# Regrouped final-stage sums of the RK4 step: part of the work moved between GpSimd and VectorE, with a new semaphore set

A Trainium2 kernel in raw Bass, reviewed for correctness before it was run.

## The reference

~~~python
import numpy as np
import jax
import jax.numpy as jnp
def _softmax(x, axis=-1):
    return jax.nn.softmax(x, axis=axis)
def _gelu(x):
    return jax.nn.gelu(x, approximate=True)
def _silu(x):
    return jax.nn.silu(x)
def _sigmoid(x):
    return jax.nn.sigmoid(x)
def _layernorm(x, axis=-1, eps=1e-05):
    m = jnp.mean(x, axis=axis, keepdims=True)
    v = jnp.var(x, axis=axis, keepdims=True)
    return (x - m) / jnp.sqrt(v + eps)
def _scatter_add(tgt, idx, src, axis=0):
    return tgt.at[idx].add(src)
def _segment_sum(src, seg, n):
    return jax.ops.segment_sum(src, seg, n)
kernel_name = 'mk_cond_resid_d1_seqx_r4_2e2794'
def setup_inputs(seed: int=0):
    np.random.seed(seed)
    _w = jnp.asarray
    def _rec_inputs():
        import jax
        import jax.numpy as jnp
        _rk = jax.random.key(seed)
        x = 8.748e-05 + 1 * jax.random.normal(jax.random.fold_in(_rk, 1), (16, 256, 512), jnp.float32)
        _lenS = 256 - jax.random.randint(jax.random.fold_in(_rk, 7), (16,), 0, max(1, 256 // 4) + 1, jnp.int32)
        _lenS2 = 256 - jax.random.randint(jax.random.fold_in(_rk, 8), (16,), 0, max(1, 256 // 4) + 1, jnp.int32)
        cond_2048 = -9.80646e-05 + 1.00041 * jax.random.normal(jax.random.fold_in(_rk, 11), (16, 512), jnp.float32)
        return (x, cond_2048)
    x, cond_2048 = _rec_inputs()
    def _L0_cond_setup():
        import jax, jax.numpy as jnp
        import numpy as np
        DT = 0.01
        EPSILON = 0.08
        ALPHA = 0.7
        BETA = 0.8
        CLAMP = 20.0
        B, T, N = (64, 128, 512)
        def _derivative(q, p, drive, coupling, bias):
            i_couple = jnp.tanh(q) @ coupling.T
            dq = q - q ** 3 / 3.0 - p + drive + i_couple + bias
            dp = EPSILON * (q + ALPHA - BETA * p)
            return (dq, dp)
        def _rk4_step(q, p, drive, coupling, bias):
            dq1, dp1 = _derivative(q, p, drive, coupling, bias)
            dq2, dp2 = _derivative(q + 0.5 * DT * dq1, p + 0.5 * DT * dp1, drive, coupling, bias)
            dq3, dp3 = _derivative(q + 0.5 * DT * dq2, p + 0.5 * DT * dp2, drive, coupling, bias)
            dq4, dp4 = _derivative(q + DT * dq3, p + DT * dp3, drive, coupling, bias)
            q_next = q + DT / 6.0 * (dq1 + 2 * dq2 + 2 * dq3 + dq4)
            p_next = p + DT / 6.0 * (dp1 + 2 * dp2 + 2 * dp3 + dp4)
            q_next = jnp.clip(q_next, -CLAMP, CLAMP)
            p_next = jnp.clip(p_next, -CLAMP, CLAMP)
            return (q_next, p_next)
        key = jax.random.key(seed)
        k1, k2, k3, k4 = jax.random.split(key, 4)
        return {'q0': jax.random.normal(k1, (B, N), dtype=jnp.float32), 'p0': jax.random.normal(k2, (B, N), dtype=jnp.float32), 'input_drive_seq': jax.random.normal(k3, (B, T, N), dtype=jnp.float32), 'coupling': jax.random.normal(k4, (N, N), dtype=jnp.float32) * 0.01, 'bias': jnp.zeros((N,), dtype=jnp.float32)}
    _L0_cond_all = _L0_cond_setup()
    _L0_cond_in = {k: v for k, v in _L0_cond_all.items() if k in ('coupling', 'bias')}
    del _L0_cond_all
    return {'x': x, 'cond_2048': cond_2048, 'L0_cond_coupling': _L0_cond_in['coupling'], 'L0_cond_bias': _L0_cond_in['bias']}
def reference(x, cond_2048, L0_cond_coupling, L0_cond_bias):
    import jax
    import jax.numpy as jnp
    def _L0_cond_ref(q0, p0, input_drive_seq, coupling, bias):
        import jax, jax.numpy as jnp
        import numpy as np
        DT = 0.01
        EPSILON = 0.08
        ALPHA = 0.7
        BETA = 0.8
        CLAMP = 20.0
        B, T, N = (64, 128, 512)
        def _derivative(q, p, drive, coupling, bias):
            i_couple = jnp.tanh(q) @ coupling.T
            dq = q - q ** 3 / 3.0 - p + drive + i_couple + bias
            dp = EPSILON * (q + ALPHA - BETA * p)
            return (dq, dp)
        def _rk4_step(q, p, drive, coupling, bias):
            dq1, dp1 = _derivative(q, p, drive, coupling, bias)
            dq2, dp2 = _derivative(q + 0.5 * DT * dq1, p + 0.5 * DT * dp1, drive, coupling, bias)
            dq3, dp3 = _derivative(q + 0.5 * DT * dq2, p + 0.5 * DT * dp2, drive, coupling, bias)
            dq4, dp4 = _derivative(q + DT * dq3, p + DT * dp3, drive, coupling, bias)
            q_next = q + DT / 6.0 * (dq1 + 2 * dq2 + 2 * dq3 + dq4)
            p_next = p + DT / 6.0 * (dp1 + 2 * dp2 + 2 * dp3 + dp4)
            q_next = jnp.clip(q_next, -CLAMP, CLAMP)
            p_next = jnp.clip(p_next, -CLAMP, CLAMP)
            return (q_next, p_next)
        drive_tbn = jnp.swapaxes(input_drive_seq, 0, 1)
        def scan_fn(carry, drive):
            q, p = carry
            q, p = _rk4_step(q, p, drive, coupling, bias)
            return ((q, p), q)
        (_, _), q_trace_tbn = jax.lax.scan(scan_fn, (q0, p0), drive_tbn)
        return jnp.swapaxes(q_trace_tbn, 0, 1)
    x = x + _L0_cond_ref(cond_2048, cond_2048, x, L0_cond_coupling, L0_cond_bias)
    return x
_drawn_inputs = setup_inputs
def setup_inputs(seed=0):
    import zlib
    import numpy as np
    out = dict(_drawn_inputs(seed))
    spreads = {'L0_cond_bias': (0.0, 0.1)}
    factors = {}
    for name, (base, spread) in spreads.items():
        noise = np.random.default_rng([zlib.crc32(name.encode()), seed]).standard_normal(out[name].shape)
        drawn = base * np.exp(spread * noise) if base else spread * noise
        out[name] = jnp.asarray(drawn.astype(out[name].dtype))
    for name, factor in factors.items():
        out[name] = (out[name] * factor).astype(out[name].dtype)
    return out
~~~

## The kernel before

This version passed the check below.

~~~python
import concourse.bass as bass
from concourse import mybir
from contextlib import ExitStack
fp32 = mybir.dt.float32
fp16 = mybir.dt.float16
u32 = mybir.dt.uint32
ALU = mybir.AluOpType
ACT = mybir.ActivationFunctionType
AX = mybir.AxisListType
DT, EPSILON, ALPHA, BETA, CLAMP = 0.01, 0.08, 0.7, 0.8, 20.0
LO = 2048.0
H3 = [0.5 * DT, DT, DT / 6]
H_OF = [0, 0, 1, 2]
G_TIMES = [H3[m] / H3[0] for m in H_OF]
def build(nc, x, cond, coupling, bias, out):
    B, T, N = x.shape
    P = 128
    J = N // P
    F = J * B
    K = 4
    CH = 4
    NCH = T // CH
    ROWS = B * CH
    SG = K * CH
    x_chunks = x.rearrange("b (c t) n -> c b t n", t=CH)
    out_chunks = out.rearrange("b (c t) (h jj n) -> c jj b t h n", t=CH, jj=2, n=P)
    ctx = ExitStack()
    with ctx:
        def sb(name, shape, dt=fp32):
            return ctx.enter_context(nc.sbuf_tensor(name, shape, dt))
        def bank(name):
            return ctx.enter_context(nc.psum_tensor(name, [P, 512], fp32))
        def sem(name):
            return ctx.enter_context(nc.semaphore(name))
        ident = sb("ident", [P, P])
        c_nat = sb("c_nat", [P, J, N])
        w_scaled = sb("w_scaled", [P, N])
        w_rest = sb("w_rest", [P, N])
        w_hi = sb("w_hi", [P, J, N], fp16)
        w_lo = sb("w_lo", [P, J, N], fp16)
        c_top = sb("c_top", [P, 4])
        inv_s = sb("inv_s", [P, 1])
        s_up = sb("s_up", [P, 1])
        scales = sb("scales", [P, 4])
        bounds = sb("bounds", [P, 2])
        cond_nat = sb("cond_nat", [B, N])
        bias_nat = sb("bias_nat", [J, P])
        bias3 = sb("bias3", [P, 3, F])
        x_nat = sb("x_nat", [ROWS, N])
        x_t = sb("x_t", [P, CH, F])
        x3 = sb("x3", [P, 3, F])
        drive3 = sb("drive3", [P, 3, F])
        y_t = sb("y_t", [P, F * CH])
        y_nat = sb("y_nat", [P, J // 2, P])
        q_in = sb("q_in", [P, K, F])
        q0 = sb("q0", [P, F])
        p_in = sb("p_in", [P, K, F])
        p_new = sb("p_new", [P, F])
        t_hilo = sb("t_hilo", [P, J, 2, B], fp16)
        t_full = sb("t_full", [P, F])
        spare = sb("spare", [P, 1])
        t_lo_top = sb("t_lo_top", [P, 2])
        q_sq = sb("q_sq", [P, F])
        cubic = sb("cubic", [P, F])
        q_drive3 = sb("q_drive3", [P, 3, F])
        base = sb("base", [P, K, F])
        pre = sb("pre", [P, K, F])
        part = sb("part", [P, F])
        leak = sb("leak", [P, K, F])
        alpha3 = sb("alpha3", [P, 3, F])
        p_off = sb("p_off", [P, 2, F])
        base_last = sb("base_last", [P, F])
        dq = sb("dq", [P, 3, F])
        dq_twice = sb("dq_twice", [P, F])
        dq_sum2 = sb("dq_sum2", [P, F])
        dq_sum = sb("dq_sum", [P, F])
        leak_twice = sb("leak_twice", [P, 2, F])
        leak_sum = sb("leak_sum", [P, 4, F])
        q_true = sb("q_true", [P, F])
        g_banks = [bank(f"g_ps{i}") for i in range(4)]
        g_ps = [[g_banks[2 * odd + h][:, 0:F].rearrange("p (j part b) -> p j part b", j=J // 2, part=2)
                 for h in range(2)] for odd in range(2)]
        wt_ps = g_banks[0:2]
        x_ps = bank("x_ps")[:, 0:F * CH]
        y_ps = bank("y_ps")[:, 0:J // 2 * P].rearrange("p (h n) -> p h n", n=P)
        setup_ps = bank("setup_ps")[:, 0:F + J]
        ident_zeroed, ident_ready = sem("ident_zeroed"), sem("ident_ready")
        coupling_in, cond_in, bias_in = sem("coupling_in"), sem("cond_in"), sem("bias_in")
        top_of_rows, top_of_all, setup_chain = sem("top_of_rows"), sem("top_of_all"), sem("setup_chain")
        weights_turned, weights_taken = sem("weights_turned"), sem("weights_taken")
        setup_turned, bias_ready, scales_ready = sem("setup_turned"), sem("bias_ready"), sem("scales_ready")
        x_in, x_turned = sem("x_in"), sem("x_turned")
        y_turned, y_out_ready, y_stored = sem("y_turned"), sem("y_out_ready"), sem("y_stored")
        x_next, drive_ready, q_clipped, p_clipped = sem("x_next"), sem("drive_ready"), sem("q_clipped"), sem("p_clipped")
        p_off_ready, q_drive_ready, q_unscaled = sem("p_off_ready"), sem("q_drive_ready"), sem("q_unscaled")
        y_done, sum_chain, sums_ready = sem("y_done"), sem("sum_chain"), sem("sums_ready")
        step_sum, p_summed = sem("step_sum"), sem("p_summed")
        leak_ready, sq_ready, cubic_ready, pre_ready = (sem("leak_ready"), sem("sq_ready"), sem("cubic_ready"),
                                                        sem("pre_ready"))
        q_ready, th_hi, th_full, th_lo = ([sem(f"{name}{h}") for h in range(2)]
                                          for name in ("q_ready", "th_hi", "th_full", "th_lo"))
        coupled, part_ready = ([sem(f"{name}{h}") for h in range(2)] for name in ("coupled", "part_ready"))
        HJ, HF = J // 2, F // 2
        def half(t, h):
            return t[:, h * HF:(h + 1) * HF].rearrange("p (j b) -> p j b", j=HJ)
        def over_chunks(eng, body):
            body(0, True, False)
            with eng.Fori(1, NCH - 1) as i:
                body(i, False, False)
            body(NCH - 1, False, True)
        block = ctx.enter_context(nc.Block())
        @block.sync
        def _(sp):
            sp.dma_start(c_nat[:, :, :], coupling.rearrange("(j p) m -> p j m", p=P)).then_inc(coupling_in, 16)
            sp.dma_start(cond_nat[:, :], cond).then_inc(cond_in, 16)
            sp.dma_start(bias_nat[:, :], bias.rearrange("(j p) -> j p", p=P)).then_inc(bias_in, 16)
            sp.dma_start(x_nat[:, :], x_chunks[0]).then_inc(x_in, 16)
            def chunk(i, first, last):
                if not last:
                    sp.wait_ge(x_turned, i + 1)
                if not first:
                    store(i - 1)
                    sp.wait_ge(y_stored, 32 * i)
                if not last:
                    sp.dma_start(x_nat[:, :], x_chunks[i + 1]).then_inc(x_in, 16)
            def store(c):
                sp.wait_ge(y_out_ready, c + 1)
                for jj in range(2):
                    sp.dma_start(out_chunks[c, jj], y_nat[jj * ROWS:(jj + 1) * ROWS, :, :]).then_inc(y_stored, 16)
            over_chunks(sp, chunk)
            store(NCH - 1)
            sp.wait_ge(y_stored, 32 * NCH)
        @block.tensor
        def _(pe):
            pe.wait_ge(ident_ready, 1)
            pe.wait_ge(cond_in, 16)
            for j in range(J):
                pe.transpose(setup_ps[:, j * B:(j + 1) * B], cond_nat[:, j * P:(j + 1) * P], ident[0:B, 0:B])
            pe.wait_ge(bias_in, 16)
            pe.transpose(setup_ps[:, F:F + J], bias_nat[:, :], ident[0:J, 0:J]).then_inc(setup_turned, 1)
            pe.wait_ge(coupling_in, 16)
            for k in range(J):
                if k >= 2:
                    pe.wait_ge(weights_taken, k - 1)
                for j in range(J):
                    last = pe.transpose(wt_ps[k % 2][:, j * P:(j + 1) * P], c_nat[:, j, k * P:(k + 1) * P], ident[:, :])
                last.then_inc(weights_turned, 1)
            def turn_x(c):
                for j in range(J):
                    last = pe.transpose(x_ps[:, j * ROWS:(j + 1) * ROWS], x_nat[:, j * P:(j + 1) * P],
                                        ident[0:ROWS, 0:ROWS])
                last.then_inc(x_turned, 1)
            def turn_y(c):
                pe.wait_ge(y_done, CH * (c + 1))
                for h in range(J // 2):
                    last = pe.transpose(y_ps[:, h, :], y_t[:, h * P:(h + 1) * P], ident[:, :])
                last.then_inc(y_turned, 1)
            pe.wait_ge(x_in, 16)
            turn_x(0)
            pe.wait_ge(weights_taken, J)
            def block_products(odd, j, k, w, out_cols, t_cols, start=False, stop=False):
                return pe.matmul(g_ps[odd][j // HJ][:, j % HJ, out_cols, :], w[:, k, j * P:(j + 1) * P], t_hilo[:, k, t_cols, :],
                                 start=start, stop=stop, skip_group_check=True)
            def couple(n, odd):
                for h in range(2):
                    pe.wait_ge(th_hi[h], n + 1)
                    for j in range(J):
                        for k in range(h * HJ, (h + 1) * HJ):
                            block_products(odd, j, k, w_lo, 1, 0, start=(j % HJ == 0 and k == 0))
                for jh in range(2):
                    for h in range(2):
                        if jh == 0:
                            pe.wait_ge(th_lo[h], n + 1)
                        for j in range(jh * HJ, (jh + 1) * HJ):
                            for k in range(h * HJ, (h + 1) * HJ):
                                last = block_products(odd, j, k, w_hi, slice(0, 2), slice(0, 2), stop=(k == J - 1))
                    last.then_inc(coupled[jh], 1)
            def chunk(i, first, last):
                for s in range(CH):
                    for k in range(K):
                        if s == CH - 1 and k == 1 and not last:
                            pe.wait_ge(th_hi[0], SG * i + K * s + k + 1)
                            pe.wait_ge(x_in, 16 * (i + 2))
                        couple(SG * i + K * s + k, k % 2)
                        if s == 0 and k == 2 and not first:
                            turn_y(i - 1)
                        if s == CH - 1 and k == 1 and not last:
                            turn_x(i + 1)
            over_chunks(pe, chunk)
            turn_y(NCH - 1)
        @block.scalar
        def _(act):
            act.preload_act_table(ACT.Tanh)
            act.wait_ge(scales_ready, 1)
            scale_regs = []
            for m in range(4):
                reg = act.alloc_register(f"scale{m}")
                act.reg_load(reg, scales[0:1, m:m + 1].bitcast(u32))
                scale_regs.append(reg)
            one_over_s, s_h = scale_regs[0], scale_regs[1:]
            def take_x(step, s):
                src = x_ps[:, s:F * CH:CH]
                act.copy(x_t[:, s, :], src)
                for m in range(3):
                    last = act.activation(x3[:, m, :], src, ACT.Copy, scale=s_h[m])
                last.then_inc(x_next, 1)
            act.wait_ge(x_turned, 1)
            take_x(0, 0)
            def tanh_parts(n, k, step):
                for h in range(2):
                    act.wait_ge(q_ready[h], n + 1)
                    act.activation(t_hilo[:, h * HJ:(h + 1) * HJ, 0, :], half(q_in[:, k, :], h), ACT.Tanh,
                                   scale=one_over_s).then_inc(th_hi[h], 1)
                    act.activation(t_full[:, h * HF:(h + 1) * HF], q_in[:, k, h * HF:(h + 1) * HF], ACT.Tanh,
                                   scale=one_over_s).then_inc(th_full[h], 1)
                if k == 0:
                    act.wait_ge(q_clipped, step + 1)
                act.activation(q_sq[:, :], q0[:, :] if k == 0 else q_in[:, k, :], ACT.Square,
                               scale=one_over_s).then_inc(sq_ready, 1)
                if k == 0:
                    act.activation(q_true[:, :], q0[:, :], ACT.Copy, scale=one_over_s).then_inc(q_unscaled, 1)
            def chunk(i, first, last):
                for s in range(CH):
                    for k in range(K):
                        step = CH * i + s
                        tanh_parts(SG * i + K * s + k, k, step)
                        if k == 2 and not (last and s == CH - 1):
                            act.wait_ge(drive_ready, step + 1)
                            if s == CH - 1:
                                act.wait_ge(x_turned, i + 2)
                            take_x(step + 1, (s + 1) % CH)
                        if s == 0 and k == 3 and not first:
                            take_y(i - 1)
            def take_y(c):
                act.wait_ge(y_turned, c + 1)
                act.copy(y_nat[:, :, :], y_ps[:, :, :]).then_inc(y_out_ready, 1)
            over_chunks(act, chunk)
            act.wait_ge(y_stored, 32 * (NCH - 1))
            act.wait_ge(q_clipped, T + 1)
            act.activation(q_true[:, :], q0[:, :], ACT.Copy, scale=one_over_s).then_inc(q_unscaled, 1)
            take_y(NCH - 1)
        LINKS = 10
        @block.gpsimd
        def _(pool):
            nc.gpsimd.memset(ident[:, :], 0.0).then_inc(ident_zeroed, 1)
            pool.wait_ge(ident_zeroed, 1)
            nc.gpsimd.affine_select(out=ident[:, :], in_=ident[:, :], compare_op=ALU.not_equal, fill=1.0, base=0,
                                    pattern=[[-1, P]], channel_multiplier=1).then_inc(ident_ready, 1)
            pool.wait_ge(top_of_rows, 1)
            nc.gpsimd.partition_all_reduce(c_top[:, 3:4], c_top[:, 2:3], P, bass.bass_isa.ReduceOp.max).then_inc(top_of_all, 1)
            pool.wait_ge(bias_ready, 1)
            def add_bias(step):
                pool.wait_ge(x_next, step + 1)
                pool.tensor_tensor(drive3[:, :, :], x3[:, :, :], bias3[:, :, :], ALU.add).then_inc(drive_ready, 1)
            add_bias(0)
            def finish_step(step, s):
                pool.wait_ge(q_unscaled, step + 2)
                pool.tensor_tensor(y_t[:, s:F * CH:CH], q_true[:, :], x_t[:, s, :], ALU.add).then_inc(y_done, 1)
            def chunk(i, first, last):
                for s in range(CH):
                    step = CH * i + s
                    n = SG * i + K * s
                    links = [0]
                    def link(ins):
                        links[0] += 1
                        ins.then_inc(sum_chain, 1)
                        return LINKS * step + links[0]
                    def add(dst, a, b):
                        return pool.tensor_tensor(dst, a, b, ALU.add)
                    pool.wait_ge(p_clipped, step + 1)
                    add(p_off[:, :, :], p_in[:, 0, :].unsqueeze(1).broadcast_to([P, 2, F]),
                        alpha3[:, 0:2, :]).then_inc(p_off_ready, 1)
                    pool.wait_ge(q_clipped, step + 1)
                    pool.wait_ge(drive_ready, step + 1)
                    add(q_drive3[:, :, :], drive3[:, :, :],
                        q0[:, :].unsqueeze(1).broadcast_to([P, 3, F])).then_inc(q_drive_ready, 1)
                    pool.wait_ge(leak_ready, n + 1)
                    l0 = link(add(leak_sum[:, 0, :], leak[:, 0, :], alpha3[:, 2, :]))
                    if not (first and s == 0):
                        finish_step(step - 1, (s - 1) % CH)
                    pool.wait_ge(leak_ready, n + 2)
                    d0 = link(pool.tensor_tensor(dq[:, 0, :], q_in[:, 1, :], q0[:, :], ALU.subtract))
                    l1 = link(add(leak_twice[:, 0, :], leak[:, 1, :], leak[:, 1, :]))
                    pool.wait_ge(sum_chain, l1)
                    l2 = link(add(leak_sum[:, 1, :], leak_twice[:, 0, :], leak_sum[:, 0, :]))
                    pool.wait_ge(leak_ready, n + 3)
                    d1 = link(pool.tensor_tensor(dq[:, 1, :], q_in[:, 2, :], q0[:, :], ALU.subtract))
                    l3 = link(add(leak_twice[:, 1, :], leak[:, 2, :], leak[:, 2, :]))
                    pool.wait_ge(sum_chain, l3)
                    link(add(dq_twice[:, :], dq[:, 1, :], dq[:, 1, :]))
                    d2 = link(add(leak_sum[:, 2, :], leak_twice[:, 1, :], leak_sum[:, 1, :]))
                    pool.wait_ge(sum_chain, d2)
                    link(add(dq_sum2[:, :], dq_twice[:, :], dq[:, 0, :]))
                    if not (last and s == CH - 1):
                        add_bias(step + 1)
                    pool.wait_ge(leak_ready, n + 4)
                    d3 = link(pool.tensor_tensor(dq[:, 2, :], q_in[:, 3, :], q0[:, :], ALU.subtract))
                    add(leak_sum[:, 3, :], leak[:, 3, :], leak_sum[:, 2, :])
                    pool.wait_ge(sum_chain, d3)
                    add(dq_sum[:, :], dq_sum2[:, :], dq[:, 2, :]).then_inc(sums_ready, 1)
                    assert links[0] == LINKS
            over_chunks(pool, chunk)
            finish_step(T - 1, CH - 1)
        @block.vector
        def _(dve):
            links = [0]
            def link(ins):
                links[0] += 1
                ins.then_inc(setup_chain, 1)
                dve.wait_ge(setup_chain, links[0])
            dve.wait_ge(coupling_in, 16)
            link(dve.tensor_reduce(c_top[:, 0:1], c_nat[:, :, :], AX.XY, ALU.max))
            link(dve.tensor_reduce(c_top[:, 1:2], c_nat[:, :, :], AX.XY, ALU.min))
            dve.scalar_tensor_tensor(c_top[:, 2:3], c_top[:, 1:2], -1.0, c_top[:, 0:1], ALU.mult,
                                     ALU.max).then_inc(top_of_rows, 1)
            dve.wait_ge(top_of_all, 1)
            link(dve.tensor_scalar(inv_s[:, :], c_top[:, 3:4], H3[0], 2.0 ** -60, ALU.mult, ALU.max))
            link(dve.tensor_scalar(s_up[:, :].bitcast(u32), inv_s[:, :].bitcast(u32), 0x7F800000, None, ALU.bitwise_and))
            link(dve.tensor_scalar(inv_s[:, :], s_up[:, :], 2.0 ** -14, None, ALU.mult))
            link(dve.reciprocal(s_up[:, :], inv_s[:, :]))
            for m in range(3):
                link(dve.tensor_scalar(scales[:, 1 + m:2 + m], s_up[:, :], H3[m], None, ALU.mult))
            link(dve.tensor_scalar(bounds[:, 0:1], s_up[:, :], CLAMP, None, ALU.mult))
            link(dve.tensor_scalar(bounds[:, 1:2], s_up[:, :], -CLAMP, None, ALU.mult))
            dve.tensor_copy(scales[:, 0:1], inv_s[:, :]).then_inc(scales_ready, 1)
            dve.wait_ge(setup_turned, 1)
            for m in range(3):
                bias_cols = setup_ps[:, F:F + J].unsqueeze(2).broadcast_to([P, J, B])
                link(dve.tensor_scalar(bias3[:, m, :].rearrange("p (j b) -> p j b", j=J), bias_cols, scales[:, 1 + m:2 + m], None,
                                       ALU.mult))
            for m, a in enumerate((H3[0] * EPSILON * ALPHA, H3[1] * EPSILON * ALPHA, 6 * ALPHA)):
                link(dve.memset(part[:, :], a))
                link(dve.tensor_scalar(alpha3[:, m, :], part[:, :], s_up[:, 0:1], None, ALU.mult))
            dve.tensor_scalar(p_in[:, 0, :], setup_ps[:, 0:F], s_up[:, 0:1], None, ALU.mult).then_inc(p_clipped, 1)
            dve.tensor_scalar(q_in[:, 0, :], setup_ps[:, 0:F], s_up[:, 0:1], None, ALU.mult).then_inc(bias_ready, 1)
            for k in range(J):
                dve.wait_ge(weights_turned, k + 1)
                link(dve.tensor_scalar(w_scaled[:, :], wt_ps[k % 2][:, :], H3[0], s_up[:, 0:1], ALU.mult, ALU.mult))
                link(dve.tensor_copy(w_hi[:, k, :], w_scaled[:, :]))
                link(dve.scalar_tensor_tensor(w_rest[:, :], w_hi[:, k, :], -1.0, w_scaled[:, :], ALU.mult, ALU.add))
                dve.tensor_scalar(w_lo[:, k, :], w_rest[:, :], LO, None, ALU.mult).then_inc(weights_taken, 1)
                dve.wait_ge(weights_taken, k + 1)
            for h in range(2):
                dve.sem_inc(q_ready[h], 1)
            def clip_q(n):
                dve.wait_ge(q_ready[1], n + 1)
                dve.tensor_scalar(q0[:, :], q_in[:, 0, :], bounds[:, 0:1], bounds[:, 1:2], ALU.min,
                                  ALU.max).then_inc(q_clipped, 1)
            def split_tanh(h):
                dve.tensor_tensor_reduce(t_hilo[:, h * HJ:(h + 1) * HJ, 1, :], half(t_full, h),
                                         t_hilo[:, h * HJ:(h + 1) * HJ, 0, :], LO, 0.0, ALU.subtract, ALU.max,
                                         t_lo_top[:, h:h + 1]).then_inc(th_lo[h], 1)
            def take_leak(k, q):
                dve.scalar_tensor_tensor(leak[:, k, :], p_in[:, k, :], -BETA, q, ALU.mult,
                                         ALU.add).then_inc(leak_ready, 1)
            def next_p(k):
                return dve.scalar_tensor_tensor(p_in[:, k + 1, :], leak[:, k, :], H3[H_OF[k]] * EPSILON,
                                                p_off[:, H_OF[k], :], ALU.mult, ALU.add)
            def less_p(k):
                dve.scalar_tensor_tensor(base[:, k, :], p_in[:, k, :], -H3[H_OF[k]], q_drive3[:, H_OF[k], :],
                                         ALU.mult, ALU.add)
            def take_cubic(n, q):
                dve.wait_ge(sq_ready, n + 1)
                dve.scalar_tensor_tensor(cubic[:, :], q_sq[:, :], -3.0, q, ALU.add, ALU.mult).then_inc(cubic_ready, 1)
            def take_pre(k, base_k):
                dve.scalar_tensor_tensor(pre[:, k, :], cubic[:, :], -H3[H_OF[k]] / 3.0, base_k, ALU.mult,
                                         ALU.add).then_inc(pre_ready, 1)
            def ahead(n, k, step):
                q = q0[:, :] if k == 0 else q_in[:, k, :]
                if k == 0:
                    clip_q(n)
                dve.wait_ge(th_full[0], n + 1)
                if k == 0:
                    dve.wait_ge(q_clipped, step + 1)
                else:
                    dve.wait_ge(q_ready[1], n + 1)
                take_leak(k, q)
                split_tanh(0)
                dve.wait_ge(th_full[1], n + 1)
                if k == 0:
                    dve.memset(spare[:, :], 0.0)
                else:
                    less_p(k)
                split_tanh(1)
                if k == 0:
                    dve.wait_ge(q_drive_ready, step + 1)
                    less_p(0)
                if k < K - 1:
                    dve.wait_ge(leak_ready, n + 1)
                    next_p(k)
                    take_cubic(n, q)
                    dve.wait_ge(cubic_ready, n + 1)
                    take_pre(k, base[:, k, :])
                else:
                    take_cubic(n, q)
                    dve.wait_ge(sums_ready, step + 1)
                    dve.wait_ge(th_lo[1], n + 1)
                    dve.scalar_tensor_tensor(base_last[:, :], dq_sum[:, :], 1.0 / 3.0, base[:, 3, :], ALU.mult,
                                             ALU.add).then_inc(step_sum, 1)
                    dve.scalar_tensor_tensor(p_new[:, :], leak_sum[:, 3, :], DT * EPSILON / 6.0, p_in[:, 0, :],
                                             ALU.mult, ALU.add).then_inc(p_summed, 1)
                    dve.wait_ge(step_sum, step + 1)
                    take_pre(3, base_last[:, :])
                    dve.wait_ge(p_summed, step + 1)
                    dve.tensor_scalar(p_in[:, 0, :], p_new[:, :], bounds[:, 0:1], bounds[:, 1:2], ALU.min,
                                      ALU.max).then_inc(p_clipped, 1)
            def close(n, k):
                for h in range(2):
                    dve.wait_ge(coupled[h], n + 1)
                    if h == 0:
                        dve.wait_ge(pre_ready, n + 1)
                    dve.scalar_tensor_tensor(half(part, h), g_ps[k % 2][h][:, :, 1, :], G_TIMES[k] / LO,
                                             half(pre[:, k, :], h), ALU.mult, ALU.add).then_inc(part_ready[h], 1)
                for h in range(2):
                    dve.wait_ge(part_ready[h], n + 1)
                    dve.scalar_tensor_tensor(half(q_in[:, (k + 1) % K, :], h), g_ps[k % 2][h][:, :, 0, :], G_TIMES[k],
                                             half(part, h), ALU.mult, ALU.add).then_inc(q_ready[h], 1)
            ahead(0, 0, 0)
            def chunk(i, first, last):
                for s in range(CH):
                    for k in range(K):
                        n = SG * i + K * s + k
                        step = CH * i + s
                        close(n, k)
                        if k < K - 1:
                            ahead(n + 1, k + 1, step)
                        elif not (last and s == CH - 1):
                            ahead(n + 1, 0, step + 1)
            over_chunks(dve, chunk)
            clip_q(K * T)
_INS = ["x", "cond_2048", "L0_cond_coupling", "L0_cond_bias"]
def kernel(**inputs):
    import numpy as _np
    import concourse.bacc as _bacc
    from concourse import mybir as _mybir
    from concourse.bass_utils import run_bass_kernel_spmd as _run
    nc = _bacc.Bacc("TRN2", target_bir_lowering=False, num_devices=1)
    arrays, args = {}, []
    for name in _INS:
        a = _np.ascontiguousarray(inputs[name])
        arrays[f"in_{name}"] = a
        args.append(nc.dram_tensor(f"in_{name}", a.shape, _mybir.dt.from_np(a.dtype), kind="ExternalInput").ap())
    shape = tuple(inputs["x"].shape)
    args.append(nc.dram_tensor("out_0", shape, _mybir.dt.float32, kind="ExternalOutput").ap())
    build(nc, *args)
    r = _run(nc, [arrays], core_ids=[0])
    return r.results[0]["out_0"]
~~~

## The change

The change shortens VectorE's waits at the ends of each Runge-Kutta step. GpSimd now folds the first two stage increments, weighted by the constant tile `thirds`, into `q_last` while stage 3 is still being computed, so VectorE only adds `q_in[:, 3, :] / 3` at the end. At stage 0, VectorE computes `slope0` from the drive and p before q is clipped, so it no longer waits there for `q_drive3`. The leak sum gets its own semaphore, p is finished after `pre` is released, and each half's tanh wait is carried by a small memset into `spare`.

~~~diff
--- before.py
+++ after.py
@@ -57,9 +57,9 @@
         p_in = sb("p_in", [P, K, F])
         p_new = sb("p_new", [P, F])
         t_hilo = sb("t_hilo", [P, J, 2, B], fp16)
         t_full = sb("t_full", [P, F])
-        spare = sb("spare", [P, 1])
+        spare = sb("spare", [P, 2])
         t_lo_top = sb("t_lo_top", [P, 2])
         q_sq = sb("q_sq", [P, F])
         cubic = sb("cubic", [P, F])
         q_drive3 = sb("q_drive3", [P, 3, F])
@@ -69,12 +69,15 @@
         leak = sb("leak", [P, K, F])
         alpha3 = sb("alpha3", [P, 3, F])
         p_off = sb("p_off", [P, 2, F])
         base_last = sb("base_last", [P, F])
-        dq = sb("dq", [P, 3, F])
-        dq_twice = sb("dq_twice", [P, F])
-        dq_sum2 = sb("dq_sum2", [P, F])
-        dq_sum = sb("dq_sum", [P, F])
+        slope0 = sb("slope0", [P, F])
+        dq = sb("dq", [P, 2, F])
+        dq_less = sb("dq_less", [P, F])
+        dq_part = sb("dq_part", [P, 2, F])
+        q_middle = sb("q_middle", [P, F])
+        q_last = sb("q_last", [P, F])
+        thirds = sb("thirds", [P, 2, F])
         leak_twice = sb("leak_twice", [P, 2, F])
         leak_sum = sb("leak_sum", [P, 4, F])
         q_true = sb("q_true", [P, F])
         g_banks = [bank(f"g_ps{i}") for i in range(4)]
@@ -92,10 +95,11 @@
         x_in, x_turned = sem("x_in"), sem("x_turned")
         y_turned, y_out_ready, y_stored = sem("y_turned"), sem("y_out_ready"), sem("y_stored")
         x_next, drive_ready, q_clipped, p_clipped = sem("x_next"), sem("drive_ready"), sem("q_clipped"), sem("p_clipped")
         p_off_ready, q_drive_ready, q_unscaled = sem("p_off_ready"), sem("q_drive_ready"), sem("q_unscaled")
-        y_done, sum_chain, sums_ready = sem("y_done"), sem("sum_chain"), sem("sums_ready")
-        step_sum, p_summed = sem("step_sum"), sem("p_summed")
+        y_done, sum_chain, q_last_ready, leaks_summed = (sem("y_done"), sem("sum_chain"), sem("q_last_ready"),
+                                                         sem("leaks_summed"))
+        base_ready, base_last_ready, p_summed = sem("base_ready"), sem("base_last_ready"), sem("p_summed")
         leak_ready, sq_ready, cubic_ready, pre_ready = (sem("leak_ready"), sem("sq_ready"), sem("cubic_ready"),
                                                         sem("pre_ready"))
         q_ready, th_hi, th_full, th_lo = ([sem(f"{name}{h}") for h in range(2)]
                                           for name in ("q_ready", "th_hi", "th_full", "th_lo"))
@@ -238,9 +242,9 @@
             act.wait_ge(y_stored, 32 * (NCH - 1))
             act.wait_ge(q_clipped, T + 1)
             act.activation(q_true[:, :], q0[:, :], ACT.Copy, scale=one_over_s).then_inc(q_unscaled, 1)
             take_y(NCH - 1)
-        LINKS = 10
+        LINKS = 11
         @block.gpsimd
         def _(pool):
             nc.gpsimd.memset(ident[:, :], 0.0).then_inc(ident_zeroed, 1)
             pool.wait_ge(ident_zeroed, 1)
@@ -266,39 +270,47 @@
                         ins.then_inc(sum_chain, 1)
                         return LINKS * step + links[0]
                     def add(dst, a, b):
                         return pool.tensor_tensor(dst, a, b, ALU.add)
+                    def less(dst, a, b):
+                        return pool.tensor_tensor(dst, a, b, ALU.subtract)
+                    def times(dst, a, b):
+                        return pool.tensor_tensor(dst, a, b, ALU.mult)
                     pool.wait_ge(p_clipped, step + 1)
                     add(p_off[:, :, :], p_in[:, 0, :].unsqueeze(1).broadcast_to([P, 2, F]),
                         alpha3[:, 0:2, :]).then_inc(p_off_ready, 1)
                     pool.wait_ge(q_clipped, step + 1)
                     pool.wait_ge(drive_ready, step + 1)
                     add(q_drive3[:, :, :], drive3[:, :, :],
                         q0[:, :].unsqueeze(1).broadcast_to([P, 3, F])).then_inc(q_drive_ready, 1)
                     pool.wait_ge(leak_ready, n + 1)
-                    l0 = link(add(leak_sum[:, 0, :], leak[:, 0, :], alpha3[:, 2, :]))
+                    link(add(leak_sum[:, 0, :], leak[:, 0, :], alpha3[:, 2, :]))
                     if not (first and s == 0):
                         finish_step(step - 1, (s - 1) % CH)
                     pool.wait_ge(leak_ready, n + 2)
-                    d0 = link(pool.tensor_tensor(dq[:, 0, :], q_in[:, 1, :], q0[:, :], ALU.subtract))
-                    l1 = link(add(leak_twice[:, 0, :], leak[:, 1, :], leak[:, 1, :]))
-                    pool.wait_ge(sum_chain, l1)
-                    l2 = link(add(leak_sum[:, 1, :], leak_twice[:, 0, :], leak_sum[:, 0, :]))
+                    step_1 = link(less(dq[:, 0, :], q_in[:, 1, :], q0[:, :]))
+                    twice = link(add(leak_twice[:, 0, :], leak[:, 1, :], leak[:, 1, :]))
+                    pool.wait_ge(sum_chain, step_1)
+                    step_1 = link(less(dq_less[:, :], dq[:, 0, :], q0[:, :]))
+                    pool.wait_ge(sum_chain, twice)
+                    link(add(leak_sum[:, 1, :], leak_twice[:, 0, :], leak_sum[:, 0, :]))
+                    pool.wait_ge(sum_chain, step_1)
+                    step_1 = link(times(dq_part[:, 0, :], dq_less[:, :], thirds[:, 0, :]))
+                    pool.wait_ge(sum_chain, step_1)
+                    link(add(q_middle[:, :], dq_part[:, 0, :], q_drive3[:, 2, :]))
                     pool.wait_ge(leak_ready, n + 3)
-                    d1 = link(pool.tensor_tensor(dq[:, 1, :], q_in[:, 2, :], q0[:, :], ALU.subtract))
-                    l3 = link(add(leak_twice[:, 1, :], leak[:, 2, :], leak[:, 2, :]))
-                    pool.wait_ge(sum_chain, l3)
-                    link(add(dq_twice[:, :], dq[:, 1, :], dq[:, 1, :]))
-                    d2 = link(add(leak_sum[:, 2, :], leak_twice[:, 1, :], leak_sum[:, 1, :]))
-                    pool.wait_ge(sum_chain, d2)
-                    link(add(dq_sum2[:, :], dq_twice[:, :], dq[:, 0, :]))
+                    step_2 = link(less(dq[:, 1, :], q_in[:, 2, :], q0[:, :]))
+                    twice = link(add(leak_twice[:, 1, :], leak[:, 2, :], leak[:, 2, :]))
+                    pool.wait_ge(sum_chain, step_2)
+                    step_2 = link(times(dq_part[:, 1, :], dq[:, 1, :], thirds[:, 1, :]))
+                    pool.wait_ge(sum_chain, step_2)
+                    add(q_last[:, :], dq_part[:, 1, :], q_middle[:, :]).then_inc(q_last_ready, 1)
+                    twice = link(add(leak_sum[:, 2, :], leak_twice[:, 1, :], leak_sum[:, 1, :]))
+                    pool.wait_ge(leak_ready, n + 4)
+                    pool.wait_ge(sum_chain, twice)
+                    add(leak_sum[:, 3, :], leak[:, 3, :], leak_sum[:, 2, :]).then_inc(leaks_summed, 1)
                     if not (last and s == CH - 1):
                         add_bias(step + 1)
-                    pool.wait_ge(leak_ready, n + 4)
-                    d3 = link(pool.tensor_tensor(dq[:, 2, :], q_in[:, 3, :], q0[:, :], ALU.subtract))
-                    add(leak_sum[:, 3, :], leak[:, 3, :], leak_sum[:, 2, :])
-                    pool.wait_ge(sum_chain, d3)
-                    add(dq_sum[:, :], dq_sum2[:, :], dq[:, 2, :]).then_inc(sums_ready, 1)
                     assert links[0] == LINKS
             over_chunks(pool, chunk)
             finish_step(T - 1, CH - 1)
         @block.vector
@@ -330,8 +342,10 @@
                                        ALU.mult))
             for m, a in enumerate((H3[0] * EPSILON * ALPHA, H3[1] * EPSILON * ALPHA, 6 * ALPHA)):
                 link(dve.memset(part[:, :], a))
                 link(dve.tensor_scalar(alpha3[:, m, :], part[:, :], s_up[:, 0:1], None, ALU.mult))
+            for m in range(2):
+                link(dve.memset(thirds[:, m, :], (m + 1) / 3.0))
             dve.tensor_scalar(p_in[:, 0, :], setup_ps[:, 0:F], s_up[:, 0:1], None, ALU.mult).then_inc(p_clipped, 1)
             dve.tensor_scalar(q_in[:, 0, :], setup_ps[:, 0:F], s_up[:, 0:1], None, ALU.mult).then_inc(bias_ready, 1)
             for k in range(J):
                 dve.wait_ge(weights_turned, k + 1)
@@ -345,9 +359,10 @@
             def clip_q(n):
                 dve.wait_ge(q_ready[1], n + 1)
                 dve.tensor_scalar(q0[:, :], q_in[:, 0, :], bounds[:, 0:1], bounds[:, 1:2], ALU.min,
                                   ALU.max).then_inc(q_clipped, 1)
-            def split_tanh(h):
+            def split_tanh(n, h):
+                carry(th_full[h], n, h)
                 dve.tensor_tensor_reduce(t_hilo[:, h * HJ:(h + 1) * HJ, 1, :], half(t_full, h),
                                          t_hilo[:, h * HJ:(h + 1) * HJ, 0, :], LO, 0.0, ALU.subtract, ALU.max,
                                          t_lo_top[:, h:h + 1]).then_inc(th_lo[h], 1)
             def take_leak(k, q):
@@ -356,52 +371,65 @@
             def next_p(k):
                 return dve.scalar_tensor_tensor(p_in[:, k + 1, :], leak[:, k, :], H3[H_OF[k]] * EPSILON,
                                                 p_off[:, H_OF[k], :], ALU.mult, ALU.add)
             def less_p(k):
-                dve.scalar_tensor_tensor(base[:, k, :], p_in[:, k, :], -H3[H_OF[k]], q_drive3[:, H_OF[k], :],
-                                         ALU.mult, ALU.add)
+                on = q_last[:, :] if k == 3 else q_drive3[:, H_OF[k], :]
+                ins = dve.scalar_tensor_tensor(base[:, k, :], p_in[:, k, :], -H3[H_OF[k]], on, ALU.mult, ALU.add)
+                if k == K - 1:
+                    ins.then_inc(base_ready, 1)
+            def carry(semaphore, n, h):
+                dve.wait_ge(semaphore, n + 1)
+                dve.memset(spare[:, h:h + 1], 0.0)
             def take_cubic(n, q):
                 dve.wait_ge(sq_ready, n + 1)
                 dve.scalar_tensor_tensor(cubic[:, :], q_sq[:, :], -3.0, q, ALU.add, ALU.mult).then_inc(cubic_ready, 1)
             def take_pre(k, base_k):
                 dve.scalar_tensor_tensor(pre[:, k, :], cubic[:, :], -H3[H_OF[k]] / 3.0, base_k, ALU.mult,
                                          ALU.add).then_inc(pre_ready, 1)
             def ahead(n, k, step):
-                q = q0[:, :] if k == 0 else q_in[:, k, :]
                 if k == 0:
+                    dve.wait_ge(drive_ready, step + 1)
+                    dve.wait_ge(p_clipped, step + 1)
+                    dve.scalar_tensor_tensor(slope0[:, :], p_in[:, 0, :], -H3[0], drive3[:, 0, :], ALU.mult, ALU.add)
                     clip_q(n)
-                dve.wait_ge(th_full[0], n + 1)
-                if k == 0:
                     dve.wait_ge(q_clipped, step + 1)
+                    take_leak(k, q0[:, :])
+                    split_tanh(n, 0)
+                    dve.tensor_tensor(base[:, 0, :], slope0[:, :], q0[:, :], ALU.add)
+                    split_tanh(n, 1)
+                    take_cubic(n, q0[:, :])
+                    dve.wait_ge(p_off_ready, step + 1)
+                    dve.wait_ge(leak_ready, n + 1)
+                    next_p(k)
+                elif k < K - 1:
+                    if k == 1:
+                        dve.wait_ge(q_drive_ready, step + 1)
+                    less_p(k)
+                    dve.wait_ge(q_ready[1], n + 1)
+                    take_leak(k, q_in[:, k, :])
+                    split_tanh(n, 0)
+                    split_tanh(n, 1)
+                    take_cubic(n, q_in[:, k, :])
+                    dve.wait_ge(leak_ready, n + 1)
+                    next_p(k)
                 else:
                     dve.wait_ge(q_ready[1], n + 1)
-                take_leak(k, q)
-                split_tanh(0)
-                dve.wait_ge(th_full[1], n + 1)
-                if k == 0:
-                    dve.memset(spare[:, :], 0.0)
-                else:
+                    take_leak(k, q_in[:, k, :])
+                    split_tanh(n, 0)
+                    split_tanh(n, 1)
+                    dve.wait_ge(q_last_ready, step + 1)
                     less_p(k)
-                split_tanh(1)
-                if k == 0:
-                    dve.wait_ge(q_drive_ready, step + 1)
-                    less_p(0)
-                if k < K - 1:
-                    dve.wait_ge(leak_ready, n + 1)
-                    next_p(k)
-                    take_cubic(n, q)
-                    dve.wait_ge(cubic_ready, n + 1)
-                    take_pre(k, base[:, k, :])
-                else:
-                    take_cubic(n, q)
-                    dve.wait_ge(sums_ready, step + 1)
-                    dve.wait_ge(th_lo[1], n + 1)
-                    dve.scalar_tensor_tensor(base_last[:, :], dq_sum[:, :], 1.0 / 3.0, base[:, 3, :], ALU.mult,
-                                             ALU.add).then_inc(step_sum, 1)
+                    take_cubic(n, q_in[:, k, :])
+                    dve.wait_ge(base_ready, step + 1)
+                    dve.scalar_tensor_tensor(base_last[:, :], q_in[:, 3, :], 1.0 / 3.0, base[:, 3, :], ALU.mult,
+                                             ALU.add).then_inc(base_last_ready, 1)
+                    dve.wait_ge(base_last_ready, step + 1)
+                dve.wait_ge(cubic_ready, n + 1)
+                take_pre(k, base_last[:, :] if k == K - 1 else base[:, k, :])
+                if k == K - 1:
+                    dve.wait_ge(leaks_summed, step + 1)
                     dve.scalar_tensor_tensor(p_new[:, :], leak_sum[:, 3, :], DT * EPSILON / 6.0, p_in[:, 0, :],
                                              ALU.mult, ALU.add).then_inc(p_summed, 1)
-                    dve.wait_ge(step_sum, step + 1)
-                    take_pre(3, base_last[:, :])
                     dve.wait_ge(p_summed, step + 1)
                     dve.tensor_scalar(p_in[:, 0, :], p_new[:, :], bounds[:, 0:1], bounds[:, 1:2], ALU.min,
                                       ALU.max).then_inc(p_clipped, 1)
             def close(n, k):
~~~

## The check

The check is the build for the chip, then a run in the instruction-level simulator with its race detector on. The run must end, and the outputs must be finite and agree with the reference within bounds. The ways it can end:

A. it passes
B. a data race: two accesses to the same memory (SBUF, PSUM or DRAM) that nothing orders, a PSUM bank conflict among them
C. a semaphore race: a wait that different increments can meet, or an increment or clear that is not ordered with a wait and can change what the wait sees
D. deadlock or hang: instructions wait on each other for ever, whether the build finds the cycle, the simulator stops, or the run times out
E. NaN or inf turns up in an output or on the way
F. wrong values: finite, but they differ from the reference by more than the check allows
G. a read of memory that was never written or still holds another tile's data, or an access out of bounds
H. the build refuses the kernel: no space, an operand or instruction that the hardware rules do not allow, or a check of the builder such as low-precision accumulation
I. the chip stops the program with an error

## The review, before the run

Sizes: B=16, T=256, F=64, K=4, CH=4, NCH=64. Below, n is stage 0 of a step.

**Algebra.** GpSimd builds `q_middle = (q1 - 2*q0)/3 + q0 + drive`, then `q_last = q_middle + 2/3*(q2 - q0)`. VectorE adds `-h*p` and `q3/3`. The total is `q0 + drive - h*p + [(q1-q0) + 2(q2-q0) + (q3-q0)]/3`, which equals the old sum. `thirds` holds 1/3 and 2/3 through `(m + 1) / 3.0`. A few more fp32 roundings of size eps·|q| per step over 256 steps stay small. Scaling is by a power of two.

**sum_chain.** The links in order are leak_sum0 1, dq0 2, leak_twice0 3, dq_less 4, leak_sum1 5, dq_part0 6, q_middle 7, dq1 8, leak_twice1 9, dq_part1 10, leak_sum2 11. That matches `LINKS = 11`. Each read follows a wait at or past its producer: dq_less on 2, leak_sum1 on 3, dq_part0 on 4, q_middle on 6, dq_part1 on 8, q_last on 10 (covers 7), leak_sum2 on that same wait (covers 5 and 9), leak_sum3 on 11. `q_drive3[:, 2, :]` is written by GpSimd before link 1, so the wait on 6 covers it. The final value is 2816, against 2560 before.

**q0 overwrite.** This was guarded by `sums_ready`, which is gone. GpSimd's last q0 read is now dq1, and dq1 precedes `q_last_ready`. VectorE executes `dve.wait_ge(q_last_ready, step + 1)` at k=3, before the next `clip_q`. ScalarE's Square and `q_true` reads precede the stage-1 `sq_ready` that VectorE waits for. The same `q_last_ready` wait frees `q_in[1]`, `q_in[2]` and `q_true`, because `finish_step(step - 1)` comes earlier in the GpSimd stream. GpSimd no longer reads `q_in[3]`.

**drive3, the least trusted place.** It has a new reader, VectorE's `slope0`. RAW: `dve.wait_ge(drive_ready, step + 1)`. WAR: `add_bias(step + 1)` now follows `pool.wait_ge(leak_ready, n + 4)`, and that increment is issued by VectorE after `slope0`. ScalarE's rewrite of `x3` still waits on `drive_ready`.

**Deadlock.** VectorE waits for `drive_ready` before clipping q. That needs `x_next`, which ScalarE issues in the previous step at k=2. At a chunk end that needs `x_turned`, from PE after k=1. Neither needs the coming clip. `q_last_ready` needs only `leak_ready` n+3, from stage 2. `leaks_summed` needs n+4, issued at the start of stage 3 before VectorE waits. No cycle.

**VectorE RAW.** The Trainium skill's VectorE page says the drain between ops does not protect a same-engine read-after-write, so each pair needs a wait:
- `slope0` to `base[0]`: the `q_clipped` wait covers it, since the clip is later in the same stream.
- `base[0..2]` to `take_pre`: `cubic_ready`, from a later op.
- `base[3]`, `base_last`: `base_ready`, `base_last_ready`.
- `next_p` to the early `less_p`: `pre_ready` in `close`.
- p: `p_summed`, then `p_clipped` before `slope0`.

**p_off.** Stage 0 dropped the `q_drive_ready` wait that covered it, but gained `dve.wait_ge(p_off_ready, step + 1)`. That also protects `p_in[0]` from overwrite while GpSimd reads it. `q_drive_ready` is waited at k=1, before `q_drive3` is first used by VectorE.

**leak and leak_sum.** `leaks_summed` is awaited before p is finished, so all four leak slots are free for the next step. `leak_sum[3]` is rewritten only after the next `p_clipped`.

**q_last, q_drive3.** GpSimd rewrites them in the next step after `p_clipped`, which follows `less_p(2)` and `less_p(3)`.

**spare.** The two columns avoid a write over the preceding memset in one stage. Between stages, the `cubic_ready` wait orders them.

**Setup and end.** `thirds` is linked before `bias_ready`, on which GpSimd waits. `add_bias` runs 256 times and the largest `drive_ready` wait is 256. `q_unscaled` reaches 257 for `finish_step(255)`. PE, DMA and PSUM code are untouched. The SBUF growth is about 1 KiB per partition. `dq` with two slots is indexed only 0 and 1.

Chances: A 91, B 3, C 1, D 1, E 0.5, F 2, G 0.5, H 0.8, I 0.2.
Forecast: A.

## The result

The version passed the check.

## An earlier try

An earlier version of this change failed with a data race:

~~~text
RaceCondition: Single-core race (core 0)
WRITE(spare) without proper synchronization with prior op WRITE(spare) which is DVE instruction #46, but this WRITE is only synchronized with DVE instructions through #44.
Prior Instruction I-3042 : DVE Memset wait:S[th_full0]>=1 out=[dt.float32@spare_set:[[1, 128], [1, 1]]] mode=Const constant=0 
Current Instruction I-3046 : DVE Memset wait:S[th_full1]>=1 out=[dt.float32@spare_set:[[1, 128], [1, 1]]] mode=Const constant=0 
~~~

From that version to this one:

~~~diff
--- before.py
+++ after.py
@@ -58,7 +58,7 @@
         p_new = sb("p_new", [P, F])
         t_hilo = sb("t_hilo", [P, J, 2, B], fp16)
         t_full = sb("t_full", [P, F])
-        spare = sb("spare", [P, 1])
+        spare = sb("spare", [P, 2])
         t_lo_top = sb("t_lo_top", [P, 2])
         q_sq = sb("q_sq", [P, F])
         cubic = sb("cubic", [P, F])
@@ -361,7 +361,7 @@
                 dve.tensor_scalar(q0[:, :], q_in[:, 0, :], bounds[:, 0:1], bounds[:, 1:2], ALU.min,
                                   ALU.max).then_inc(q_clipped, 1)
             def split_tanh(n, h):
-                carry(th_full[h], n)
+                carry(th_full[h], n, h)
                 dve.tensor_tensor_reduce(t_hilo[:, h * HJ:(h + 1) * HJ, 1, :], half(t_full, h),
                                          t_hilo[:, h * HJ:(h + 1) * HJ, 0, :], LO, 0.0, ALU.subtract, ALU.max,
                                          t_lo_top[:, h:h + 1]).then_inc(th_lo[h], 1)
@@ -376,9 +376,9 @@
                 ins = dve.scalar_tensor_tensor(base[:, k, :], p_in[:, k, :], -H3[H_OF[k]], on, ALU.mult, ALU.add)
                 if k == K - 1:
                     ins.then_inc(base_ready, 1)
-            def carry(semaphore, n):
+            def carry(semaphore, n, h):
                 dve.wait_ge(semaphore, n + 1)
-                dve.memset(spare[:, :], 0.0)
+                dve.memset(spare[:, h:h + 1], 0.0)
             def take_cubic(n, q):
                 dve.wait_ge(sq_ready, n + 1)
                 dve.scalar_tensor_tensor(cubic[:, :], q_sq[:, :], -3.0, q, ALU.add, ALU.mult).then_inc(cubic_ready, 1)
@@ -398,6 +398,7 @@
                     split_tanh(n, 1)
                     take_cubic(n, q0[:, :])
                     dve.wait_ge(p_off_ready, step + 1)
+                    dve.wait_ge(leak_ready, n + 1)
                     next_p(k)
                 elif k < K - 1:
                     if k == 1:
~~~

## Why

The only failure shown is the earlier try's race on `spare`. There, `spare` was a single column and `carry` wrote all of it, so the two `split_tanh` calls of a stage each wrote the same bytes.

The message can be counted out. The setup issues 42 VectorE compute instructions: 13 through the `scales` copy, 3 for `bias3`, 6 for `alpha3`, 2 for `thirds`, 2 for `p_in` and `q_in`, and 16 for the weights. Stage 0 with n=0 then gives `slope0` #43, the clip #44, `take_leak` #45 and the first memset #46. The waits `S[th_full0]>=1` and `S[th_full1]>=1` also mean n=0.

The last wait on VectorE's own work there is `dve.wait_ge(q_clipped, step + 1)`, which reaches #44. The `th_full` increments come from ScalarE and add nothing beyond that clip. So "only synchronized with DVE instructions through #44" is what the code says, and program order alone did not count.

**spare now.** `dve.memset(spare[:, h:h + 1], 0.0)` gives each half its own column. From one stage to the next the same column is written again, but `dve.wait_ge(cubic_ready, n + 1)` lies between. The cubic is issued after both memsets, and the wait is now common to all four stages.

**leak to next_p at stage 0.** The passing version also gained `dve.wait_ge(leak_ready, n + 1)` before `next_p(k)`. Without it, `th_full`, `sq_ready` and `p_off_ready` are the waits on other engines between `take_leak` and that read. ScalarE's tanh waits for `q_ready`, its Square for `q_clipped`, and GpSimd's `p_off` for `p_clipped`; none waits for this stage's `take_leak`. The order would again stop at the clip. A version lacking only this line was not run.

**slope0 to base[0].** `clip_q` is issued after `slope0`, so the `q_clipped` wait also covers the `slope0` write. Moving `slope0` below the clip would lose that cover.

**drive3.** VectorE now reads it directly. `add_bias(step + 1)` follows `pool.wait_ge(leak_ready, n + 4)`, an increment VectorE issues after `slope0`. `dve.wait_ge(drive_ready, step + 1)` orders the read after the write.

**q0 and q_true.** `sums_ready` used to hold back the next clip. Now `dve.wait_ge(q_last_ready, step + 1)` does. GpSimd's last read of `q0` is `dq[:, 1, :]`, which precedes that increment, and so does `finish_step(step - 1)`. `dve.wait_ge(leaks_summed, step + 1)` also comes before the next clip; a GpSimd read of `q0` after that increment would need another guard.

**sum_chain.** Eleven links per step match `LINKS = 11`. `q_last` reads `q_middle` (link 7) after waiting on link 10. A wrong `LINKS` would trip `assert links[0] == LINKS` while the kernel is being traced.

**p_in[0].** `dve.wait_ge(p_off_ready, step + 1)` orders both `next_p(0)` and the later overwrite of `p_in[0]` against GpSimd.

**Values.** GpSimd forms `(q1 - 2*q0)/3 + q0 + drive + 2/3*(q2 - q0)`. VectorE adds `-h*p` and `q3/3`, which is the old sum regrouped.

The pass decides the whole. It does not say which of these waits is needed on its own: apart from the `spare` change and the `leak_ready` line, which were changed together, none was left out in a run. Nor do the runs give the numerical margin or any timing.

## On a chip

No chip run is shown, so real timing, and whether the regrouping saves any, stay open. By the SBUF page of the Trainium skill, VectorE instructions with two SBUF inputs and GpSimd instructions that read SBUF block each other on a shared port, and the change adds such work on both sides; that costs time, not correctness.

## The review in hindsight

The forecast was right. What decided it was treating every VectorE pair as needing its own wait, and then naming one for `slope0`, `base`, `base_last` and p.

It also closed the place where the earlier try failed: "The two columns avoid a write over the preceding memset in one stage. Between stages, the `cubic_ready` wait orders them." Both halves are in the code; between stages the `pre_ready` and `part_ready` waits in `close` order the memsets as well.

There is a real gap. The list headed "VectorE RAW" leaves out `take_leak` to `next_p` within a stage, and its leak paragraph speaks only of reuse in the next step. That pair is held by `dve.wait_ge(leak_ready, n + 1)`, one of the lines that separates the passing version from the failing one, so it deserved an entry. The place it trusted least, `drive3`, proved sound.

## What to carry to other kernels

When instructions are moved within one engine's stream, list every same-engine pair again, including write after write on scratch that no one reads. The race detector refused two memsets of one dummy column because program order was not counted as synchronization. For each pair, find the last wait on an increment of that same engine and ask which instruction it reaches; a wait on another engine helps only if its increment comes, directly or through further engines, after a wait on an increment of the producer or of a later instruction in the producer's stream. When a semaphore is removed, check each buffer it was guarding by the way, not just the value it announced.
